# A change to a kernel

A Trainium2 kernel in raw Bass. Each change is traced through the code before it is run; then its result is given, and at the end why.

## The inputs

From the reference program:

~~~python
kernel_name = 'mk_xattn_ffn_d2_seqx_r4_b40b0f'
~~~

The reference program's inputs, by name, type and shape:

~~~text
x: float32 [2, 1024, 256]
ctx_1024: float32 [2, 77, 256]
mask_BxS2_bf1: bool [2, 77]
L0_xattn_Wq: float32 [256, 256]
L0_xattn_bq: float32 [256]
L0_xattn_Wk: float32 [256, 256]
L0_xattn_bk: float32 [256]
L0_xattn_Wv: float32 [256, 256]
L0_xattn_bv: float32 [256]
L0_xattn_Wo: float32 [256, 256]
L0_xattn_bo: float32 [256]
L0_xattn_rk_table: float32 [257, 16]
L0_xattn_rv_table: float32 [257, 16]
L0_ffn_router_weight: float32 [8, 256]
L0_ffn_router_bias: float32 [8]
L0_ffn_gate_up_proj: float32 [8, 256, 1024]
L0_ffn_gate_up_bias: float32 [8, 1024]
L0_ffn_down_proj: float32 [8, 512, 256]
L0_ffn_down_bias: float32 [8, 256]
L1_xattn_ln_x_g: float32 [256]
L1_xattn_ln_x_b: float32 [256]
L1_xattn_ln_l_g: float32 [256]
L1_xattn_ln_l_b: float32 [256]
L1_xattn_qn_g: float32 [64]
L1_xattn_kn_g: float32 [64]
L1_xattn_Wq: float32 [256, 1024]
L1_xattn_Wkv: float32 [256, 2048]
L1_xattn_Wout: float32 [1024, 256]
L1_xattn_bout: float32 [256]
L1_ffn_Wg: float32 [256, 8]
L1_ffn_W1: float32 [8, 256, 1024]
L1_ffn_b1: float32 [8, 1024]
L1_ffn_W2: float32 [8, 1024, 256]
L1_ffn_b2: float32 [8, 256]
~~~

## The kernel

This version passes the check below. Parts that the changes do not touch are left out, as marked.

~~~python
from contextlib import ExitStack, contextmanager
import concourse.bass as bass
from concourse import mybir
import numpy as np
F32 = mybir.dt.float32
F32R = mybir.dt.float32r
BF16 = mybir.dt.bfloat16
I32 = mybir.dt.int32
U32 = mybir.dt.uint32
U8 = mybir.dt.uint8
ALU = mybir.AluOpType
ACT = mybir.ActivationFunctionType
AX = mybir.AxisListType
P = 128
BATCH, SEQ, E = 2, 1024, 256
CTX = 77
TOKENS = BATCH * SEQ
TILES = TOKENS // P
EC = E // P
# ... lines 20 to 22 left out
REACH = 128
GROUP = P // D0
HEAD_GROUPS = H0 // GROUP
BAND = CTX + P - 1
V0 = D0 + 1
NEAR = 2
BANK = 512
NE = 8
TOPK = 2
SLOT_COLS = TOPK * TILES
BLOCKS = TOPK * TOKENS // P + NE
DUMP = TOPK * TOKENS
H1, D1 = 16, 64
KEYS = SEQ + CTX
KT_TILES = SEQ // P + 1
PAIRS = H1 // 2
# ... lines 39 to 45 left out
        self.engine, self.sem, self.n = engine, sem, 0
# ... lines 47 to 52 left out
def layer_norm(nc, name, src, dst, ident, dstT=None, gain=None, shift=None, store=None):
    with phase(nc) as ctx:
        sb = lambda n, s, d=F32: ctx.enter_context(nc.sbuf_tensor(f"{name}_{n}", s, d))
        sem = lambda n: nc.alloc_semaphore(f"{name}_{n}")
# ... lines 57 to 61 left out
        turned = [ctx.enter_context(nc.psum_tensor(f"{name}_turned{i}", [P, EC, P], F32)) for i in range(4)]
# ... lines 63 to 95 left out
        def _(act):
            for t in range(TILES if dstT is not None else 0):
# ... lines 98 to 101 left out
                else:
                    for c in range(EC):
                        ins = nc.scalar.activation(dstT[:, c, cols], turned[t % 4][:, c, :], ACT.Identity,
                                                   bias=shift[:, c:c + 1], scale=gain[:, c:c + 1])
# ... lines 106 to 130 left out
def layer0_attention(nc, I, xres, ident):
    with phase(nc) as ctx:
        sb = lambda n, s, d=F32: ctx.enter_context(nc.sbuf_tensor(f"a0_{n}", s, d))
        sem = lambda n: nc.alloc_semaphore(f"a0_{n}")
# ... lines 135 to 147 left out
        with ExitStack() as c2:
            sb2 = lambda n, s, d=F32: c2.enter_context(nc.sbuf_tensor(f"a0p_{n}", s, d))
# ... lines 150 to 153 left out
            W = {n: sb2(n, [P, EC, E]) for n in ("Wq", "Wk", "Wv")}
            ctxT = sb2("ctxT", [P, EC, BATCH * CTX])
# ... lines 156 to 167 left out
            step, bias_ready, tails = sem2("step"), sem2("bias_ready"), sem2("tails")
# ... lines 169 to 211 left out
                            ins = nc.tensor.matmul(pq[i % 4][:, :], W["Wq"][:, c, g * P:(g + 1) * P],
                                                   xnT[:, c, n * BANK:(n + 1) * BANK], start=c == 0, stop=c == EC - 1)
                        ins.then_inc(q_done, 1)
            @block.scalar
            def _(act):
# ... lines 217 to 221 left out
                for g in range(EC):
                    for n in range(TOKENS // BANK):
                        i = g * (TOKENS // BANK) + n
                        act.wait_ge(q_done, i + 1)
                        nc.scalar.activation(QT[:, g, n * BANK:(n + 1) * BANK], pq[i % 4][:, :], ACT.Identity,
                                             bias=bqs[:, g:g + 1], scale=D0 ** -0.5).then_inc(q_out, 1)
# ... lines 228 to 258 left out
        GB = GROUP // 2
        SB = H0 // GB
# ... lines 261 to 266 left out
        peak = sb("peak", [P, 2, H0])
        prob = sb("prob", [P, 3, CTX, H0])
        near_prob = sb("near_prob", [P, NN, CTX, H0])
        band_prob = sb("band_prob", [P, 2, BAND, H0])
        probT = sb("probT", [P, 2, GROUP, P])
        rsum = sb("rsum", [P, H0])
        O = sb("O", [P, H0, D0])
        OT = sb("OT", [P, EC, P])
        yb = sb("yb", [P, E])
        ps = ctx.enter_context(nc.psum_tensor("a0_ps", [P, SB, BANK], F32))
        pt = ctx.enter_context(nc.psum_tensor("a0_pt", [P, GROUP, P], F32))
        po = ctx.enter_context(nc.psum_tensor("a0_po", [P, H0, V0], F32))
        py = ctx.enter_context(nc.psum_tensor("a0_py", [P, BANK], F32))
# ... lines 280 to 284 left out
        o_out, ot_done, ot_out, y_done, y_out = (sem(n) for n in ("o_out", "ot_done", "ot_out", "y_done", "y_out"))
        step = sem("step")
# ... lines 287 to 295 left out
        ahead = [range(until[i - 1] if i else 1, until[i]) for i in range(TILES)]
# ... lines 297 to 323 left out
        def _(pe):
# ... lines 325 to 346 left out
            for i, t in enumerate(value_order):
# ... lines 348 to 351 left out
                for r, blocks in enumerate(rounds(t)):
# ... lines 353 to 356 left out
                    for j, (h, c) in enumerate(blocks):
                        if c is None:
                            ins = nc.tensor.transpose(pt[0:CTX, j, :], prob_of(t)[:, :, h], ident[:, :])
                        else:
                            rows = slice(c * (BAND // 2), (c + 1) * (BAND // 2))
# ... lines 362 to 368 left out
                    for j, (h, c) in enumerate(blocks):
                        rhs = vones[:, far, b, h, :] if c is None else rv[:, near_tiles.index(t) % NEAR, c, :]
                        rows = CTX if c is None else BAND // 2
# ... lines 372 to 386 left out
        def _(act):
# ... lines 388 to 403 left out
            for i, t in enumerate(value_order):
                for j in ahead[i]:
                    soft(j)
                for r, blocks in enumerate(rounds(t)):
# ... lines 408 to 410 left out
                    rows = CTX if blocks[0][1] is None else BAND // 2
# ... lines 412 to 416 left out
        def _(dve):
            s = Steps(dve, step)
            def shift(i):
                t = soft_order[i]
                dve.wait_ge(s_done, i + 1)
                src = ps[:, :, 0:GB * CTX].rearrange("p b (h k) -> p b h k", h=GB)
                if t in near_tiles:
# ... lines 424 to 429 left out
                    src = biased[:, :, :].rearrange("p (b h) k -> p b h k", b=SB)
# ... lines 431 to 452 left out
def route(nc, name, I, layer, xnT, lists):
    with phase(nc) as ctx:
        sb = lambda n, s, d=F32: ctx.enter_context(nc.sbuf_tensor(f"{name}_{n}", s, d))
        sem = lambda n: nc.alloc_semaphore(f"{name}_{n}")
# ... lines 457 to 460 left out
        before = sb("before", [P, P])
# ... lines 462 to 471 left out
        first = sb("first", [P, TILES])
# ... lines 473 to 481 left out
        part = sb("part", [P, 2, SLOT_COLS], I32)
# ... lines 483 to 497 left out
        loaded, step, shifted, exps = sem("loaded"), sem("step"), sem("shifted"), sem("exps")
# ... lines 499 to 533 left out
        def _(dve):
# ... lines 535 to 573 left out
            src, k = 0, 1
            while k < SLOT_COLS:
# ... lines 576 to 578 left out
                src, k = 1 - src, 2 * k
# ... lines 580 to 585 left out
            src, k = 0, 1
            while k < NE:
# ... lines 588 to 590 left out
                src, k = 1 - src, 2 * k
# ... lines 592 to 627 left out
def experts(nc, name, layer, ident, lists, xn_rows, y_rows, up, down, bup, bdown, weights_ready, ff):
# ... lines 629 to 633 left out
    with phase(nc) as ctx:
        sb = lambda n, s, d=F32: ctx.enter_context(nc.sbuf_tensor(f"{name}_{n}", s, d))
        sem = lambda n: nc.alloc_semaphore(f"{name}_{n}")
        ps = lambda n, s: ctx.enter_context(nc.psum_tensor(f"{name}_{n}", s, F32))
# ... lines 638 to 647 left out
        py = ps("py", [P, BANK])
# ... lines 649 to 652 left out
        step, gate_ready, sig_ready = sem("step"), sem("gate_ready"), sem("sig_ready")
        block = ctx.enter_context(nc.Block())
        def steps(engine, body):
# ... lines 656 to 721 left out
        def _(act):
# ... lines 723 to 727 left out
            def body(s, q, first, last):
# ... lines 729 to 736 left out
                if not isinstance(s, int) or s < BLOCKS:
# ... lines 738 to 740 left out
                    else:
# ... lines 742 to 744 left out
                        nc.scalar.activation(sig[:, :], h[:, q, 0:ff], ACT.Sigmoid, scale=1.702).then_inc(sig_ready, 1)
            steps(act, body)
        @block.vector
        def _(dve):
            v = nc.vector
            dve.wait_ge(weights_ready[0], weights_ready[1])
            def body(s, q, first, last):
# ... lines 752 to 768 left out
                if layer == 0 and (not isinstance(s, int) or s < BLOCKS):
# ... lines 770 to 772 left out
                    v.tensor_tensor(a[:, q, :], h[:, q, 0:ff], sig[:, :], ALU.mult).then_inc(step, 1)
                    dve.wait_ge(step, s * 2 + 2)
                    v.scalar_tensor_tensor(a[:, q, :], h[:, q, ff:], 1.0, a[:, q, :], ALU.add, ALU.mult).then_inc(a_done, 1)
            steps(dve, body)
def combine(nc, name, gates, y_rows, xres):
    with phase(nc) as ctx:
        got = [ctx.enter_context(nc.sbuf_tensor(f"{name}_got{i}", [P, TOPK, E], F32)) for i in range(4)]
        loaded = [nc.alloc_semaphore(f"{name}_loaded{i}") for i in range(4)]
        added, half = nc.alloc_semaphore(f"{name}_added"), nc.alloc_semaphore(f"{name}_half")
        rows = y_rows[0:DUMP, :].rearrange("(k t p) e -> t p k e", k=TOPK, p=P)
        block = ctx.enter_context(nc.Block())
        @block.sync
        def _(sp):
            for t in range(TILES):
                if t >= 4:
                    sp.wait_ge(added, t - 3)
                sp.dma_start(got[t % 4][:, :, :], rows[t]).then_inc(loaded[t % 4], 16)
        @block.vector
        def _(dve):
            for t in range(TILES):
                dve.wait_ge(loaded[t % 4], 16 * (t // 4 + 1))
                nc.vector.scalar_tensor_tensor(xres[:, t, :], got[t % 4][:, 0, :], gates[:, 0, t:t + 1], xres[:, t, :],
                                               ALU.mult, ALU.add).then_inc(half, 1)
                dve.wait_ge(half, t + 1)
                nc.vector.scalar_tensor_tensor(xres[:, t, :], got[t % 4][:, 1, :], gates[:, 1, t:t + 1], xres[:, t, :],
                                               ALU.mult, ALU.add).then_inc(added, 1)
def mixture(nc, I, xres, ident, layer):
# ... lines 800 to 806 left out
    y_rows = nc.dram_tensor(f"{name}_y_rows", [DUMP + BLOCKS * P, E], F32).ap()
    with phase(nc) as ctx:
        gates = ctx.enter_context(nc.sbuf_tensor(f"{name}_gates", [P, TOPK, TILES], F32))
        with ExitStack() as c2:
# ... lines 811 to 816 left out
            with nc.Block() as block:
                @block.sync
                def _(sp):
                    for e in range(NE):
                        sp.dma_start(up[:, e], I[wup][e].rearrange("(c p) n -> p c n", p=P)).then_inc(weights_loaded, 16)
                    sp.dma_start(bup[:, :, :].rearrange("p e n -> p (e n)"),
                                 I[wbup].to_broadcast([P, NE * E * 4])).then_inc(weights_loaded, 16)
                    sp.dma_start(bdown[:, :, :].rearrange("p e n -> p (e n)"),
                                 I[wbdown].to_broadcast([P, NE * E])).then_inc(weights_loaded, 16)
            with ExitStack() as c3:
                xn = c3.enter_context(nc.sbuf_tensor(f"{name}_xn", [P, TILES, E], F32))
                xnT = c3.enter_context(nc.sbuf_tensor(f"{name}_xnT", [P, EC, TOKENS], F32))
                layer_norm(nc, f"{name}ln", xres, xn, ident, xnT, store=xn_rows)
                route(nc, f"{name}r", I, layer, xnT, lists)
            down = sb("down", [P, NE, FC, E])
            with nc.Block() as block:
                @block.sync
                def _(sp):
                    for e in range(NE):
                        sp.dma_start(down[:, e], I[wdown][e].rearrange("(c p) n -> p c n", p=P)).then_inc(weights_loaded, 16)
            experts(nc, f"{name}e", layer, ident, lists, xn_rows, y_rows, up, down, bup, bdown,
                    (weights_loaded, 16 * (2 * NE + 2)), ff)
        combine(nc, f"{name}c", gates, y_rows, xres)
class Pair:
    def __init__(self, g, b, hp, parity):
        self.g, self.b, self.hp, self.parity = g, b, hp, parity
    def next(self):
# ... lines 844 to 870 stand in the diff
            for r in range(2):
                body(Pair(i * 2 + (b * PAIRS + r), b, i * 2 + r, r))
        for hp in (PAIRS - 2, PAIRS - 1):
            body(Pair(b * PAIRS + hp, b, hp, hp % 2))
def layer1_attention(nc, I, xres, ident):
    with phase(nc) as outer:
        o_rows = nc.dram_tensor("a1_o_rows", [TOKENS, H1 * D1], F32).ap()
        attn = outer.enter_context(ExitStack())
        sb = lambda n, s, d=F32: attn.enter_context(nc.sbuf_tensor(f"a1_{n}", s, d))
        sem = lambda n: nc.alloc_semaphore(f"a1_{n}")
        latT = sb("latT", [P, EC, TOKENS])
        ctxT = sb("ctxT", [P, EC, BATCH * CTX])
        Wq = sb("Wq", [P, EC, H1 * D1])
        Wkv = sb("Wkv", [P, EC, 2 * H1 * D1])
        valid = sb("valid", [CTX, BATCH])
        gamma = sb("gamma", [P, 1])
        with ExitStack() as c2:
            sb2 = lambda n, s, d=F32: c2.enter_context(nc.sbuf_tensor(f"a1n_{n}", s, d))
# ... lines 889 to 900 left out
            var, expo, rstd = sb2("var", [CTX, BATCH]), sb2("expo", [CTX, BATCH]), sb2("rstd", [CTX, BATCH])
            cn = sb2("cn", [CTX, BATCH, E])
            pc = c2.enter_context(nc.psum_tensor("a1_pc", [P, EC, BATCH, 128], F32))
            loaded, step, expo_set, var_done, rstd_done = (sem2(n) for n in ("loaded", "step", "expo_set", "var_done", "rstd_done"))
            cn_done, pc_done, ctxT_done, gamma_done = (sem2(n) for n in ("cn_done", "pc_done", "ctxT_done", "gamma_done"))
            with nc.Block() as block:
                @block.sync
                def _(sp):
                    for dst, src in ((lng, "ln_l_g"), (lnb, "ln_l_b"), (cng, "ln_x_g"), (cnb, "ln_x_b")):
                        sp.dma_start(dst[:, :], I[f"L1_xattn_{src}"]).then_inc(loaded, 16)
                    sp.dma_start(qg[:, :], I["L1_xattn_qn_g"]).then_inc(loaded, 16)
                    sp.dma_start(kg[:, :], I["L1_xattn_kn_g"]).then_inc(loaded, 16)
                    sp.dma_start(mask[:, :, :].rearrange("p b k -> p (b k)"),
                                 I["mask"].to_broadcast([P, BATCH * CTX])).then_inc(loaded, 16)
                    sp.dma_start(maskT[:, :], I["maskT"]).then_inc(loaded, 16)
                    sp.dma_start(c[:, :, :], I["ctx"].rearrange("b k e -> k b e")).then_inc(loaded, 16)
                    sp.dma_start(Wq[:, :, :], I["L1_xattn_Wq"].rearrange("(c p) n -> p c n", p=P)).then_inc(loaded, 16)
                    sp.dma_start(Wkv[:, :, :], I["L1_xattn_Wkv"].rearrange("(c p) n -> p c n", p=P)).then_inc(loaded, 16)
                    sp.wait_ge(loaded, 176)
                @block.gpsimd
                def _(pool):
# ... lines 922 to 924 left out
                    nc.gpsimd.tensor_tensor(rstd[:, :], var[:, :], expo[:, :], ALU.pow).then_inc(rstd_done, 1)
                @block.vector
                def _(dve):
# ... lines 928 to 938 left out
                    v.tensor_scalar(var[:, :], moments[:, :, 1], LN_EPS, None, ALU.add).then_inc(var_done, 1)
                    dve.wait_ge(rstd_done, 1)
                    for b in range(BATCH):
                        v.tensor_scalar(cn[:, b, :], c[:, b, :], moments[:, b, 0:1], rstd[:, b:b + 1],
                                        ALU.subtract, ALU.mult).then_inc(cn_done, 1)
                @block.tensor
                def _(pe):
                    pe.wait_ge(cn_done, BATCH)
                    for b in range(BATCH):
                        for e in range(EC):
                            ins = nc.tensor.transpose(pc[:, e, b, 0:CTX], cn[:, b, e * P:(e + 1) * P], ident[0:CTX, 0:CTX])
                    ins.then_inc(pc_done, 1)
                @block.scalar
                def _(act):
                    act.wait_ge(loaded, 176)
                    act.wait_ge(pc_done, 1)
                    for e in range(EC):
                        nc.scalar.activation(ctxT[:, e, :].rearrange("p (b k) -> p b k", b=BATCH), pc[:, e, :, 0:CTX],
                                             ACT.Identity, bias=cnb[:, e:e + 1], scale=cng[:, e:e + 1])
            layer_norm(nc, "a1lat", xres, lat, ident)
            layer_norm(nc, "a1ln", lat, lat2, ident, latT, gain=lng, shift=lnb)
            with nc.Block() as block:
                @block.vector
                def _(dve):
# ... lines 963 to 965 left out
                    for e in range(EC):
                        x = ctxT[:, e, :].rearrange("p (b k) -> p b k", b=BATCH)
                        y = stand_in[:, e, :].rearrange("p (b k) -> p b k", b=BATCH)
                        first = latT[:, e, :].rearrange("p (b s) -> p b s", b=BATCH)[:, :, 0:1].to_broadcast([P, BATCH, CTX])
                        s.mark(v.tensor_tensor(x, x, maskf[:, :, :], ALU.mult))
                        s.after(v.tensor_tensor(y, first, maskn[:, :, :], ALU.mult))
                        s.after(v.tensor_tensor(x, x, y, ALU.add))
        W2 = KEYS + 1
        S = SEQ // P
        KHL = sb("KHL", [P, 2, 2, 2, W2], F32R)
        QHL = sb("QHL", [P, 2, 2, SEQ], F32R)
        V1 = sb("V1", [P, 2, KT_TILES, 2, D1 + 1])
        knat, qnat = sb("knat", [P, KT_TILES, P]), sb("qnat", [P, S, P])
        ksq, qsq = sb("ksq", [P, KT_TILES, P]), sb("qsq", [P, S, P])
        kvar, qvar = sb("kvar", [P, KT_TILES * 2]), sb("qvar", [P, S * 2])
        kinv, qinv = sb("kinv", [P, KT_TILES * 2]), sb("qinv", [P, S * 2])
# ... lines 982 to 988 stand in the diff
        part_peak = sb("part_peak", [P, 2, 3])
# ... lines 990 to 996 stand in the diff
        khigh, qhigh, qlow, bank_filled, part_peaked, peaked = (
            sem(n) for n in ("khigh", "qhigh", "qlow", "bank_filled", "part_peaked", "peaked"))
        exped, turned, turned_act, turned_dve, weighed, rsum_done, o_out = (
            sem(n) for n in ("exped", "turned", "turned_act", "turned_dve", "weighed", "rsum_done", "o_out"))
        o_stored = [sem(f"o_stored{i}") for i in range(2)]
        NSET = 6
        block = attn.enter_context(nc.Block())
        @block.sync
        def _(sp):
# ... lines 1006 to 1012 stand in the diff
                sp.dma_start(rows[:, :, cols], O[:, pair.parity, :, :]).then_inc(o_stored[pair.parity], 16)
            all_pairs(sp, body)
            for i in range(2):
                sp.wait_ge(o_stored[i], 16 * BATCH * PAIRS // 2 + 16)
        @block.gpsimd
        def _(pool):
            g_ = nc.gpsimd
            g_.memset(expo[:, :], -0.5).then_inc(set_up, 1)
            g_.memset(knat[:, KT_TILES - 1, :], 0.0).then_inc(set_up, 1)
            for p in range(2):
                for h in range(2):
                    g_.memset(V1[:, p, 0:S, h, D1:D1 + 1], 1.0).then_inc(set_up, 1)
# ... lines 1025 to 1042 stand in the diff
                        for d in range(2):
                            ins = g_.tensor_tensor(dup[:, :, h, d, :], src, scale, ALU.mult)
                    ins.then_inc(scaled, 1)
            body(Pair(0, 0, 0, 0), True)
# ... lines 1047 to 1224 stand in the diff
                n = pair.g * 2 + (j + 1)
                dve.wait_ge(squared, n)
# ... lines 1227 to 1264 stand in the diff
            sb3 = lambda n, s, d=F32: c3.enter_context(nc.sbuf_tensor(f"a1o_{n}", s, d))
            sem3 = lambda n: nc.alloc_semaphore(f"a1o_{n}")
            OC = H1 * D1 // P
            Wout, bout = sb3("Wout", [P, OC, E]), sb3("bout", [P, E])
            o = sb3("o", [P, 4, H1 * D1])
            oT = sb3("oT", [P, 2, OC, P])
            yb = sb3("yb", [P, 2, E])
            pT = [c3.enter_context(nc.psum_tensor(f"a1o_pT{i}", [P, OC, P], F32)) for i in range(2)]
            py = [c3.enter_context(nc.psum_tensor(f"a1o_py{i}", [P, BANK], F32)) for i in range(2)]
            w_loaded, t_done, t_out, y_done, y_out, added = (sem3(n) for n in ("w_loaded", "t_done", "t_out", "y_done", "y_out", "added"))
            o_loaded = [sem3(f"o_loaded{i}") for i in range(4)]
            with nc.Block() as block:
                @block.sync
                def _(sp):
                    sp.dma_start(Wout[:, :, :], I["L1_xattn_Wout"].rearrange("(c p) n -> p c n", p=P)).then_inc(w_loaded, 16)
                    sp.dma_start(bout[:, :], I["L1_xattn_bout"].to_broadcast([P, E])).then_inc(w_loaded, 16)
                    for t in range(TILES):
# ... lines 1282 to 1285 left out
                def _(pe):
                    def project(t):
                        pe.wait_ge(t_out, t + 1)
                        if t >= 2:
                            pe.wait_ge(y_out, t - 1)
                        for c in range(OC):
                            ins = nc.tensor.matmul(py[t % 2][:, 0:E], oT[:, t % 2, c, :], Wout[:, c, :],
                                                   start=c == 0, stop=c == OC - 1)
                        ins.then_inc(y_done, 1)
                    pe.wait_ge(w_loaded, 32)
                    for t in range(TILES):
# ... lines 1297 to 1299 left out
                        for c in range(OC):
                            ins = nc.tensor.transpose(pT[t % 2][:, c, :], o[:, t % 4, c * P:(c + 1) * P], ident[:, :])
# ... lines 1302 to 1306 left out
                def _(act):
                    for t in range(TILES):
# ... lines 1309 to 1311 left out
                        nc.scalar.activation(oT[:, t % 2, :, :], pT[t % 2][:, :, :], ACT.Copy).then_inc(t_out, 1)
# ... lines 1313 to 1328 left out
def lay_out(inputs):
# ... lines 1330 to 1339 left out
    rows = np.clip(np.arange(BAND)[None, :] - (P - 1) - P * np.arange(NEAR)[:, None], -REACH, REACH) + REACH
# ... lines 1341 to 1364 left out
def program(nc, I, out):
    with ExitStack() as ctx:
        xres = ctx.enter_context(nc.sbuf_tensor("xres", [P, TILES, E], F32))
        ident = ctx.enter_context(nc.sbuf_tensor("ident", [P, P], F32))
# ... lines 1369 to 1383 left out
~~~

## The check

Each version is built for the chip and then run in the instruction-level simulator with its race detector on. The run must end, and the outputs must be finite and agree with the reference within bounds. A version can fail by a data race, a semaphore race, a deadlock, NaN or inf, wrong values, a read of memory that it has not written, or a refusal by the build. The simulator fills memory that was never written with NaN and refuses most reads of bytes that still belong to an earlier tile.

## Change 1, to the kernel above

~~~diff
--- before.py
+++ after.py
@@ -844,27 +844,16 @@
         if isinstance(self.g, int):
             return Pair(self.g + 1, *divmod(self.g + 1, PAIRS), 1 - self.parity) if self.g + 1 < BATCH * PAIRS else None
         return Pair(self.g + 1, self.b, self.hp + 1, 1 - self.parity)
-PREPARE = ["K", "Q", "V", "K0", "K1", "Q0", "Q1"]
-ORDER = ["K", 0, 1, "Q", 2, 3, "V", 4, 5, 6, 7, "K0", 8, 9, "K1", 10, 11, "Q0", 12, "Q1", 13, 14, 15]
 UNITS = 2 * (SEQ // P)
-BY_ACT, BY_DVE = ("K", "Q", "V"), ("K0", "K1", "Q0", "Q1")
-def order(pair):
-    last = isinstance(pair.g, int) and pair.g == BATCH * PAIRS - 1
-    return [t for t in ORDER if isinstance(t, int)] if last else ORDER
-def ahead(pair, k, by):
-    k += by
-    if k >= len(order(pair)):
-        k -= len(order(pair))
-        pair = pair.next()
-        if pair is None:
-            return None
-    step = order(pair)[k]
-    return pair if isinstance(step, int) else pair.next(), step, (len(PREPARE) + pair.parity * len(ORDER) + k) % 2
-def prepared(pair, step):
-    return pair.g * len(PREPARE) + (PREPARE.index(step) + 1)
-def freed(pair, step):
-    by = BY_DVE if step in BY_DVE else BY_ACT
-    return pair.g * len(by) + (by.index(step) + 1)
+PIECES = ["Ka", "Kb", "c", "Qa", "Qb", "Va", "K0a", "K0b", "Kc", "K1a", "K1b", "Q0a", "Q1a", "Q0b", "Q1b", "Vb"]
+PROJECTED = ["Ka", "Kb", "c", "Qa", "Qb", "Va", "Vb"]
+KEY_TURNS = ["K0a", "K0b", "Kc", "K1a", "K1b"]
+QUERY_TURNS = ["Q0a", "Q1a", "Q0b", "Q1b"]
+TURNS = KEY_TURNS + QUERY_TURNS
+def count(pair, step, steps):
+    return pair.g * len(steps) + (steps.index(step) + 1)
+def ahead(pair, u, by):
+    return (pair, u + by) if u + by < UNITS else (pair.next(), u + by - UNITS)
 def all_pairs(engine, body):
     for b in range(BATCH):
         with engine.Fori(0, PAIRS // 2 - 1) as i:
@@ -982,7 +971,7 @@
         expo = sb("expo", [P, KT_TILES * 2])
         kdup = sb("kdup", [P, KT_TILES, 2, 2, D1])
         qdup = sb("qdup", [P, S, 2, 2, D1])
-        qgam = sb("qgam", [P, SEQ])
+        qgam = sb("qgam", [P, BANK])
         npeak = sb("npeak", [P, 2])
         prob = sb("prob", [P, 2, KEYS])
         probT = sb("probT", [P, 2, KT_TILES, P])
@@ -990,7 +979,8 @@
         rsum = sb("rsum", [P, 2, 2])
         O = sb("O", [P, 2, S, P])
         slot = [attn.enter_context(nc.psum_tensor(f"a1_slot{i}", [P, 3 * BANK], F32)) for i in range(2)]
-        po = [attn.enter_context(nc.psum_tensor(f"a1_po{i}", [P, 2, D1 + 1], F32)) for i in range(2)]
+        side = attn.enter_context(nc.psum_tensor("a1_side", [P, BANK], F32))
+        po = attn.enter_context(nc.psum_tensor("a1_po", [P, 2, D1 + 1], F32))
         filled, act_freed, dve_freed = sem("filled"), sem("act_freed"), sem("dve_freed")
         set_up, padded, squared, meaned, powered, scaled, summed = (
             sem(n) for n in ("set_up", "padded", "squared", "meaned", "powered", "scaled", "summed"))
@@ -1006,7 +996,7 @@
             for i in range(2):
                 sp.sem_inc(o_stored[i], 16)
             def body(pair):
-                sp.wait_ge(o_out, pair.g * (UNITS // 2) + (UNITS // 2 + 2))
+                sp.wait_ge(o_out, pair.g * (UNITS // 2) + (UNITS // 2 + 1))
                 rows = o_rows[pair.b * SEQ:(pair.b + 1) * SEQ, :].rearrange("(t p) n -> p t n", p=P)
                 hp = pair.hp
                 cols = bass.ds(hp * P, P)
@@ -1025,18 +1015,18 @@
             pool.wait_ge(set_up, NSET)
             def body(pair, first):
                 n = pair.g
-                for nat, sq, step in ((knat, ksq, "K"), (qnat, qsq, "Q")):
-                    pool.wait_ge(act_freed, freed(pair, step))
+                for nat, sq, step in ((knat, ksq, "c"), (qnat, qsq, "Qb")):
+                    pool.wait_ge(act_freed, count(pair, step, PROJECTED))
                     if not first:
                         pool.wait_ge(meaned, n * 2)
                     g_.tensor_tensor(sq[:, :, :], nat[:, :, :], nat[:, :, :], ALU.mult).then_inc(squared, 1)
-                for j, (nat, dup, var, inv, last) in enumerate(((knat, kdup, kvar, kinv, "K1"), (qnat, qdup, qvar, qinv, "Q1"))):
+                for j, (nat, dup, var, inv, last) in enumerate(((knat, kdup, kvar, kinv, "K1b"), (qnat, qdup, qvar, qinv, "Q1b"))):
                     tiles = nat.shape[1]
                     pool.wait_ge(meaned, n * 2 + (j + 1))
                     g_.tensor_tensor(inv[:, :], var[:, :], expo[:, 0:2 * tiles], ALU.pow).then_inc(powered, 1)
                     pool.wait_ge(powered, n * 2 + (j + 1))
                     if not first:
-                        pool.wait_ge(filled, prepared(Pair(pair.g - 1, 0, 0, 0), last))
+                        pool.wait_ge(filled, count(Pair(pair.g - 1, 0, 0, 0), last, PIECES))
                     for h in range(2):
                         src = nat[:, :, h * D1:(h + 1) * D1]
                         scale = inv[:, :].rearrange("p (t h) -> p t h", h=2)[:, :, h:h + 1].to_broadcast([P, tiles, D1])
@@ -1047,178 +1037,193 @@
             body(Pair(1, 0, 0, 0), False)
             with pool.Fori(2, BATCH * PAIRS) as g:
                 body(Pair(g, 0, 0, 0), False)
+        HALF = S // 2
         @block.tensor
         def _(pe):
             t_ = nc.tensor
-            def await_read(pair, step):
-                if isinstance(step, int):
-                    n = pair.g * UNITS + (step + 1)
-                    pe.wait_ge(turned_act, n)
-                    pe.wait_ge(turned_dve, n)
+            def project(out, x, W, hp):
+                for c in range(EC):
+                    ins = t_.matmul(out, x[:, c, :], W[:, c, bass.ds(hp, P)], start=c == 0, stop=c == EC - 1)
+                return ins
+            def piece(pair, step):
+                k = PIECES.index(step)
+                if k or not (isinstance(pair.g, int) and pair.g == 0):
+                    before = PIECES[k - 1]
+                    owner = pair if k else Pair(pair.g - 1, 0, 0, 0)
+                    if before in PROJECTED:
+                        pe.wait_ge(act_freed, count(owner, before, PROJECTED))
+                    else:
+                        pe.wait_ge(dve_freed, count(owner, before, TURNS))
+                b, hp = pair.b, pair.hp
+                ctx = ctxT[:, :, b * CTX:(b + 1) * CTX]
+                lo = HALF if step.endswith("b") else 0
+                if step == "c":
+                    project(side[0:CTX, 0:P], ctx, Wkv, hp * P)
+                    ins = project(side[0:CTX, P:2 * P], ctx, Wkv, hp * P + H1 * D1)
+                elif step in PROJECTED:
+                    W, off = {"K": (Wkv, 0), "V": (Wkv, H1 * D1), "Q": (Wq, 0)}[step[0]]
+                    for j in range(HALF):
+                        t = b * S + lo + j
+                        ins = project(side[:, j * P:(j + 1) * P], latT[:, :, t * P:(t + 1) * P], W, hp * P + off)
                 else:
-                    pe.wait_ge(dve_freed if step in BY_DVE else act_freed, freed(pair, step))
-            def fill(pair, step, sl):
-                out = slot[sl]
-                b = pair.b
-                if step in BY_ACT:
-                    W, off = {"K": (Wkv, 0), "V": (Wkv, H1 * D1), "Q": (Wq, 0)}[step]
-                    hp = pair.hp
-                    for j in range(S if step == "Q" else KT_TILES):
-                        lhs = latT[:, :, b * SEQ + j * P:b * SEQ + (j + 1) * P] if j < S else ctxT[:, :, b * CTX:(b + 1) * CTX]
-                        for c in range(EC):
-                            ins = t_.matmul(out[0:P if j < S else CTX, j * P:(j + 1) * P], lhs[:, c, :],
-                                            W[:, c, bass.ds(hp * P + off, P)], start=c == 0, stop=c == EC - 1)
-                    ins.then_inc(filled, 1)
-                elif step in BY_DVE:
-                    h = int(step[1])
                     pe.wait_ge(scaled, pair.g * 2 + (1 if step[0] == "K" else 2))
                     dup = kdup if step[0] == "K" else qdup
-                    for j in range(S):
-                        ins = t_.transpose(out[:, j * P:(j + 1) * P], dup[:, j, h, :, :].rearrange("p a d -> p (a d)"), ident[:, :])
-                    if step[0] == "K":
-                        ins = t_.transpose(out[:, SEQ:KEYS], dup[0:CTX, S, h, :, :].rearrange("p a d -> p (a d)"),
-                                           ident[0:CTX, 0:CTX])
-                    ins.then_inc(filled, 1)
-                else:
-                    t, h = divmod(step, 2)
-                    if step == 0:
-                        pe.wait_ge(dve_freed, freed(pair, "K1"))
-                        pe.wait_ge(qlow, pair.g * 2 + 2)
-                    q = QHL[:, pair.parity, h, t * P:(t + 1) * P]
-                    for lo, hi in ((0, BANK), (BANK, SEQ), (SEQ, W2)):
-                        for part in range(2):
-                            ins = t_.matmul(out[:, lo:hi], q, KHL[:, pair.parity, h, part, lo:hi],
-                                            start=part == 0, stop=part == 1)
-                        ins.then_inc(bank_filled, 1)
-            def turn(pair, u, sl):
+                    if step == "Kc":
+                        for h in range(2):
+                            ins = t_.transpose(side[:, h * CTX:(h + 1) * CTX], dup[0:CTX, S, h, :, :].rearrange("p a d -> p (a d)"),
+                                               ident[0:CTX, 0:CTX])
+                    else:
+                        h = int(step[1])
+                        for j in range(HALF):
+                            ins = t_.transpose(side[:, j * P:(j + 1) * P], dup[:, lo + j, h, :, :].rearrange("p a d -> p (a d)"),
+                                               ident[:, :])
+                ins.then_inc(filled, 1)
+            def score(pair, u):
+                out = slot[u % 2]
+                t, h = divmod(u, 2)
+                if u == 0:
+                    pe.wait_ge(dve_freed, count(pair, "K1b", TURNS))
+                if u in (0, 1, 2 * HALF, 2 * HALF + 1):
+                    pe.wait_ge(qlow, count(pair, QUERY_TURNS[u % 2 + (2 if u >= 2 * HALF else 0)], QUERY_TURNS))
+                q = QHL[:, pair.parity, h, t * P:(t + 1) * P]
+                for lo, hi in ((0, BANK), (BANK, SEQ), (SEQ, W2)):
+                    for part in range(2):
+                        ins = t_.matmul(out[:, lo:hi], q, KHL[:, pair.parity, h, part, lo:hi],
+                                        start=part == 0, stop=part == 1)
+                    ins.then_inc(bank_filled, 1)
+            def turn(pair, u):
+                out = slot[u % 2]
                 pe.wait_ge(exped, pair.g * UNITS + (u + 1))
                 for j in range(S):
-                    ins = t_.transpose(slot[sl][:, j * P:(j + 1) * P], prob[:, u % 2, j * P:(j + 1) * P], ident[:, :])
+                    ins = t_.transpose(out[:, j * P:(j + 1) * P], prob[:, u % 2, j * P:(j + 1) * P], ident[:, :])
                     if j == BANK // P - 1:
                         ins.then_inc(turned, 1)
-                t_.transpose(slot[sl][0:CTX, SEQ:SEQ + P], prob[:, u % 2, SEQ:KEYS], ident[:, :]).then_inc(turned, 1)
+                t_.transpose(out[0:CTX, SEQ:SEQ + P], prob[:, u % 2, SEQ:KEYS], ident[:, :]).then_inc(turned, 1)
+            def await_copies(pair, u):
+                pe.wait_ge(turned_act, pair.g * UNITS + (u + 1))
+                pe.wait_ge(turned_dve, pair.g * UNITS + (u + 1))
             def weigh(pair, u):
-                n = pair.g * UNITS + (u + 1)
                 t, h = divmod(u, 2)
-                pe.wait_ge(turned_act, n)
-                pe.wait_ge(turned_dve, n)
+                if u == 0:
+                    pe.wait_ge(act_freed, count(pair, "Vb", PROJECTED))
+                await_copies(pair, u)
                 if h == 0:
                     pe.wait_ge(o_out, pair.g * S + (t + 1))
                 for j in range(KT_TILES):
                     rows = P if j < S else CTX
-                    ins = t_.matmul(po[t % 2][:, h, :], probT[0:rows, u % 2, j, :], V1[0:rows, pair.parity, j, h, :],
+                    ins = t_.matmul(po[:, h, :], probT[0:rows, u % 2, j, :], V1[0:rows, pair.parity, j, h, :],
                                     start=j == 0, stop=j == S)
                 ins.then_inc(weighed, 1)
             start = Pair(0, 0, 0, 0)
+            for step in PIECES:
+                piece(start, step)
             pe.wait_ge(padded, 10)
-            for k, step in enumerate(PREPARE):
-                if k >= 2:
-                    await_read(start, PREPARE[k - 2])
-                fill(start, step, k % 2)
-            for k in range(2):
-                await_read(start, PREPARE[k - 2])
-                fill(*ahead(start, 0, k))
+            score(start, 0)
+            score(start, 1)
             def body(pair):
-                for k, step in enumerate(order(pair)):
-                    if isinstance(step, int):
-                        turn(pair, step, ahead(pair, k, 0)[2])
-                        if step > 0:
-                            weigh(pair, step - 1)
-                    if ahead(pair, k, 2):
-                        await_read(*ahead(pair, k, 0)[0:2])
-                        fill(*ahead(pair, k, 2))
-                    if step == UNITS - 1:
-                        weigh(pair, step)
+                after = pair.next()
+                for u in range(UNITS):
+                    turn(pair, u)
+                    if after:
+                        piece(after, PIECES[u])
+                    if u > 0:
+                        weigh(pair, u - 1)
+                    nxt = ahead(pair, u, 2)
+                    if nxt[0]:
+                        await_copies(pair, u)
+                        score(*nxt)
+                weigh(pair, UNITS - 1)
             all_pairs(pe, body)
         @block.scalar
         def _(act):
             a_ = nc.scalar
-            def read(pair, step, sl):
-                act.wait_ge(filled, prepared(pair, step))
-                src = slot[sl]
+            def piece(pair, step):
+                if step in QUERY_TURNS:
+                    return
+                act.wait_ge(filled, count(pair, step, PIECES))
                 first = isinstance(pair.g, int) and pair.g == 0
-                if step in BY_ACT:
-                    tiles = S if step == "Q" else KT_TILES
-                    view = src[:, 0:tiles * P].rearrange("p (t h d) -> p t h d", h=2, d=D1)
-                    if step == "V":
-                        V = V1[:, pair.parity]
-                        ok = valid[:, pair.b:pair.b + 1]
-                        if first:
-                            act.wait_ge(set_up, NSET)
-                        a_.activation(V[:, 0:S, :, 0:D1], view[:, 0:S], ACT.Copy)
-                        a_.activation(V[0:CTX, S, :, D1], ok.to_broadcast([CTX, 2]), ACT.Copy)
-                        a_.activation(V[0:CTX, S, :, 0:D1], view[0:CTX, S], ACT.Identity, scale=ok).then_inc(act_freed, 1)
-                        return
-                    nat = knat if step == "K" else qnat
+                lo = HALF if step.endswith("b") else 0
+                half = side[:, :].rearrange("p (t h d) -> p t h d", h=2, d=D1)
+                V = V1[:, pair.parity]
+                K = knat[:, :, :].rearrange("p t (h d) -> p t h d", h=2)
+                Q = qnat[:, :, :].rearrange("p t (h d) -> p t h d", h=2)
+                if step in ("Ka", "Qa"):
                     if first:
                         act.wait_ge(set_up, NSET)
                     else:
-                        act.wait_ge(scaled, pair.g * 2 - (1 if step == "K" else 0))
-                    nat = nat[:, :, :].rearrange("p t (h d) -> p t h d", h=2)
-                    ins = a_.activation(nat[:, 0:S], view[:, 0:S], ACT.Copy)
-                    if tiles > S:
-                        ins = a_.activation(nat[0:CTX, S], view[0:CTX, S], ACT.Copy)
-                    ins.then_inc(act_freed, 1)
-                elif step in ("K0", "K1"):
-                    a_.activation(KHL[:, pair.parity, int(step[1]), 0, 0:KEYS], src[:, 0:KEYS], ACT.Copy).then_inc(khigh, 1)
-            def exponentials(pair, u, sl):
+                        act.wait_ge(scaled, pair.g * 2 - (1 if step == "Ka" else 0))
+                if step == "c":
+                    ok = valid[:, pair.b:pair.b + 1]
+                    a_.activation(K[0:CTX, S], half[0:CTX, 0], ACT.Copy)
+                    a_.activation(V[0:CTX, S, :, D1], ok.to_broadcast([CTX, 2]), ACT.Copy)
+                    a_.activation(V[0:CTX, S, :, 0:D1], half[0:CTX, 1], ACT.Identity, scale=ok).then_inc(act_freed, 1)
+                elif step in PROJECTED:
+                    dst = {"K": K, "Q": Q}[step[0]][:, lo:lo + HALF] if step[0] != "V" else V[:, lo:lo + HALF, :, 0:D1]
+                    a_.activation(dst, half, ACT.Copy).then_inc(act_freed, 1)
+                elif step == "Kc":
+                    a_.activation(KHL[:, pair.parity, :, 0, SEQ:KEYS], side[:, 0:2 * CTX].rearrange("p (h k) -> p h k", h=2),
+                                  ACT.Copy).then_inc(khigh, 1)
+                else:
+                    a_.activation(KHL[:, pair.parity, int(step[1]), 0, lo * P:lo * P + BANK], side[:, :], ACT.Copy).then_inc(khigh, 1)
+            def exponentials(pair, u):
                 act.wait_ge(peaked, pair.g * UNITS + (u + 1))
-                a_.activation(prob[:, u % 2, :], slot[sl][:, 0:KEYS], ACT.Exp, bias=npeak[:, u % 2:u % 2 + 1]).then_inc(exped, 1)
-            def copy(pair, u, sl):
+                a_.activation(prob[:, u % 2, :], slot[u % 2][:, 0:KEYS], ACT.Exp, bias=npeak[:, u % 2:u % 2 + 1]).then_inc(exped, 1)
+            def copy(pair, u):
                 act.wait_ge(turned, (pair.g * UNITS + u) * 2 + 1)
-                a_.activation(probT[:, u % 2, 0:BANK // P, :], slot[sl][:, 0:BANK].rearrange("p (t q) -> p t q", q=P),
+                a_.activation(probT[:, u % 2, 0:BANK // P, :], slot[u % 2][:, 0:BANK].rearrange("p (t q) -> p t q", q=P),
                               ACT.Copy).then_inc(turned_act, 1)
             start = Pair(0, 0, 0, 0)
-            for k, step in enumerate(PREPARE):
-                read(start, step, k % 2)
-            assert ORDER[0] == "K" and ORDER[1] == 0
-            read(*ahead(start, 0, 0))
+            for step in PIECES:
+                piece(start, step)
+            exponentials(start, 0)
             def body(pair):
-                for k, step in enumerate(order(pair)):
-                    if isinstance(step, int):
-                        copy(*ahead(pair, k, 0))
-                    nxt = ahead(pair, k, 1)
-                    if nxt and isinstance(nxt[1], int):
+                after = pair.next()
+                for u in range(UNITS):
+                    copy(pair, u)
+                    nxt = ahead(pair, u, 1)
+                    if nxt[0]:
                         exponentials(*nxt)
-                    nxt = ahead(pair, k, 2)
-                    if nxt and not isinstance(nxt[1], int):
-                        read(*nxt)
+                    if after:
+                        piece(after, PIECES[u])
             all_pairs(act, body)
         @block.vector
         def _(dve):
             v = nc.vector
-            dve.sem_inc(o_out, 2)
+            dve.sem_inc(o_out, 1)
             for p in range(2):
                 for h in range(2):
                     for part in range(2):
                         v.memset(KHL[:, p, h, part, KEYS:W2].bitcast(F32), 0.0).then_inc(padded, 1)
             for i in range(2):
                 v.memset(slot[i][:, 2 * BANK:], 0.0).then_inc(padded, 1)
-            def read(pair, step, sl):
-                src = slot[sl]
-                if isinstance(step, int):
-                    n = (pair.g * UNITS + step) * 3
-                    part = part_peak[:, step % 2, :]
-                    for i, (lo, hi) in enumerate(((0, BANK), (BANK, SEQ), (SEQ, KEYS))):
-                        dve.wait_ge(bank_filled, n + (i + 1))
-                        v.tensor_reduce(part[:, i:i + 1], src[:, lo:hi], AX.X, ALU.max).then_inc(part_peaked, 1)
-                    dve.wait_ge(part_peaked, n + 3)
-                    v.tensor_reduce(npeak[:, step % 2:step % 2 + 1], part, AX.X, ALU.max, negate=True).then_inc(peaked, 1)
-                elif step in ("K0", "K1"):
-                    h = int(step[1])
-                    dve.wait_ge(khigh, pair.g * 2 + (h + 1))
-                    k = KHL[:, pair.parity, h]
-                    v.tensor_tensor(k[:, 1, 0:KEYS], src[:, 0:KEYS], k[:, 0, 0:KEYS], ALU.subtract).then_inc(dve_freed, 1)
-                elif step in ("Q0", "Q1"):
-                    h = int(step[1])
-                    q = QHL[:, pair.parity, h]
-                    dve.wait_ge(filled, prepared(pair, step))
-                    if h or not (isinstance(pair.g, int) and pair.g == 0):
-                        dve.wait_ge(qlow, pair.g * 2 + h)
-                    v.tensor_scalar(qgam[:, :], src[:, 0:SEQ], gamma[:, 0:1], None, ALU.mult).then_inc(dve_freed, 1)
-                    dve.wait_ge(dve_freed, freed(pair, step))
-                    v.tensor_copy(q[:, :], qgam[:, :]).then_inc(qhigh, 1)
-                    dve.wait_ge(qhigh, pair.g * 2 + (h + 1))
+            def peak(pair, u):
+                n = (pair.g * UNITS + u) * 3
+                part = part_peak[:, u % 2, :]
+                for i, (lo, hi) in enumerate(((0, BANK), (BANK, SEQ), (SEQ, KEYS))):
+                    dve.wait_ge(bank_filled, n + (i + 1))
+                    v.tensor_reduce(part[:, i:i + 1], slot[u % 2][:, lo:hi], AX.X, ALU.max).then_inc(part_peaked, 1)
+                dve.wait_ge(part_peaked, n + 3)
+                v.tensor_reduce(npeak[:, u % 2:u % 2 + 1], part, AX.X, ALU.max, negate=True).then_inc(peaked, 1)
+            def piece(pair, step):
+                lo = BANK if step.endswith("b") else 0
+                if step in KEY_TURNS:
+                    dve.wait_ge(khigh, count(pair, step, KEY_TURNS))
+                    if step == "Kc":
+                        K, src = KHL[:, pair.parity, :, :, SEQ:KEYS], side[:, 0:2 * CTX].rearrange("p (h k) -> p h k", h=2)
+                        v.tensor_tensor(K[:, :, 1], src, K[:, :, 0], ALU.subtract).then_inc(dve_freed, 1)
+                    else:
+                        K = KHL[:, pair.parity, int(step[1]), :, lo:lo + BANK]
+                        v.tensor_tensor(K[:, 1], side[:, :], K[:, 0], ALU.subtract).then_inc(dve_freed, 1)
+                elif step in QUERY_TURNS:
+                    n = count(pair, step, QUERY_TURNS)
+                    q = QHL[:, pair.parity, int(step[1]), lo:lo + BANK]
+                    dve.wait_ge(filled, count(pair, step, PIECES))
+                    if step != QUERY_TURNS[0] or not (isinstance(pair.g, int) and pair.g == 0):
+                        dve.wait_ge(qlow, n - 1)
+                    v.tensor_scalar(qgam[:, :], side[:, :], gamma[:, 0:1], None, ALU.mult).then_inc(dve_freed, 1)
+                    dve.wait_ge(dve_freed, count(pair, step, TURNS))
+                    v.tensor_copy(q, qgam[:, :]).then_inc(qhigh, 1)
+                    dve.wait_ge(qhigh, n)
                     v.tensor_tensor(q[D1:, :], qgam[D1:, :], q[D1:, :], ALU.subtract).then_inc(qlow, 1)
             def sums(pair, j):
                 sq, var = ((ksq, kvar), (qsq, qvar))[j]
@@ -1227,38 +1232,39 @@
                 v.tensor_reduce(var[:, :], sq[:, :, :].rearrange("p t (h d) -> p (t h) d", h=2), AX.X, ALU.add).then_inc(summed, 1)
                 dve.wait_ge(summed, n)
                 v.tensor_scalar(var[:, :], var[:, :], 1.0 / D1, 1e-16, ALU.mult, ALU.max).then_inc(meaned, 1)
-            def copy(pair, u, sl):
+            def copy(pair, u):
                 dve.wait_ge(turned, (pair.g * UNITS + u) * 2 + 2)
-                v.tensor_copy(probT[:, u % 2, BANK // P:, :], slot[sl][:, BANK:SEQ + P].rearrange("p (t q) -> p t q", q=P)
+                v.tensor_copy(probT[:, u % 2, BANK // P:, :], slot[u % 2][:, BANK:SEQ + P].rearrange("p (t q) -> p t q", q=P)
                               ).then_inc(turned_dve, 1)
             def normalise(pair, t):
                 dve.wait_ge(weighed, pair.g * UNITS + (2 * t + 2))
-                v.reciprocal(rsum[:, t % 2, :], po[t % 2][:, :, D1]).then_inc(rsum_done, 1)
+                v.reciprocal(rsum[:, t % 2, :], po[:, :, D1]).then_inc(rsum_done, 1)
                 dve.wait_ge(rsum_done, pair.g * S + (t + 1))
                 if t == 0:
                     dve.wait_ge(o_stored[pair.parity], (pair.g - pair.parity) * 8 + 16)
-                v.tensor_tensor(O[:, pair.parity, t, :].rearrange("p (h d) -> p h d", h=2), po[t % 2][:, :, 0:D1],
+                v.tensor_tensor(O[:, pair.parity, t, :].rearrange("p (h d) -> p h d", h=2), po[:, :, 0:D1],
                                 rsum[:, t % 2, :].unsqueeze(2).to_broadcast([P, 2, D1]), ALU.mult).then_inc(o_out, 1)
             start = Pair(0, 0, 0, 0)
             sums(start, 0)
             sums(start, 1)
-            for k, step in enumerate(PREPARE):
-                read(start, step, k % 2)
-            for k in range(2):
-                read(*ahead(start, 0, k))
+            for step in PIECES:
+                piece(start, step)
+            peak(start, 0)
+            peak(start, 1)
             def body(pair):
                 after = pair.next()
-                for k, step in enumerate(order(pair)):
-                    if isinstance(step, int):
-                        copy(*ahead(pair, k, 0))
-                        if step and step % 2 == 0:
-                            normalise(pair, step // 2 - 1)
-                        if after and step in (2, 7):
-                            sums(after, int(step == 7))
-                    if ahead(pair, k, 2):
-                        read(*ahead(pair, k, 2))
-                    if step == UNITS - 1:
-                        normalise(pair, S - 1)
+                for u in range(UNITS):
+                    copy(pair, u)
+                    if u and u % 2 == 0:
+                        normalise(pair, u // 2 - 1)
+                    nxt = ahead(pair, u, 2)
+                    if nxt[0]:
+                        peak(*nxt)
+                    if after:
+                        piece(after, PIECES[u])
+                        if PIECES[u] in ("Qa", "Va"):
+                            sums(after, int(PIECES[u] == "Va"))
+                normalise(pair, S - 1)
             all_pairs(dve, body)
         attn.close()
         with ExitStack() as c3:
~~~

### Trace

1. Hunks in order.
 - Helpers: `ORDER`, `freed` and `prepared` go; 16 `PIECES`, 7 `PROJECTED`, 9 `TURNS`, `count` and a new `ahead` arrive.
 - `qgam` shrinks from SEQ to BANK columns.
 - PSUM: two `po` tensors become `side` (one bank) plus one `po`.
 - sync: the `o_out` threshold drops by 1.
 - gpsimd: waits move to `"c"`, `"Qb"`, `"K1b"`, `"Q1b"`.
 - tensor: `piece` writes only `side`; `score` and `turn` use `slot[u % 2]`.
 - scalar and vector: `piece` reads `side`; `dve.sem_inc(o_out, 1)`; one `po`.

2. PSUM space: two slots of 3 banks make 6, `side` 512 fp32 = 2048 B makes 7, `po` 2·65·4 = 520 B lies in the eighth. The Trainium skill gives 8 banks of 2 KiB. Each score chunk (0:512, 512:1024, 1024:1102) stays within one bank, and four 128-column pieces fill `side` exactly. SBUF only shrinks.

3. Does every writer of `side` wait for its last reader? The PE waits on the piece before: `count(owner, before, PROJECTED)` on `act_freed` or `count(owner, before, TURNS)` on `dve_freed`.
 - Pair 0: Kb waits act_freed 1; K0a (after Va) waits act_freed 6; Kc waits dve_freed 2; Q0a waits 5; Vb waits dve_freed 9.
 - Pair 1: Ka takes `PIECES[-1]`, Vb of pair 0, act_freed 7. Pair 15's Ka waits 14·7+7 = 105.
 - The orders of `PROJECTED` and `TURNS` match their order in `PIECES`, so each count names the right increment.
 - Key pieces have two readers, ACT and DVE. DVE waits `khigh`, incremented by ACT's copy, before the subtraction that increments `dve_freed`, so that one count covers both and the two never read the bank together. Query pieces have DVE alone: ACT returns.

4. Are the bytes of `side` all written before they are read? "c" writes rows 0:77, columns 0:256, and ACT reads `half[0:CTX, 0]` and `half[0:CTX, 1]`, those same columns. Kc writes 2·77 = 154 columns on 128 partitions and both readers take `side[:, 0:2 * CTX]`. Other pieces write all 512 columns. Successive `start` groups share the bank, but each finishes before the next begins; the Trainium skill says first_mm clears bits, not data. The suspicion about lost partial sums has no open group to act on.

5. Shapes and values.
 - Tile index `b * S + lo + j`: Kb of batch 1 covers tiles 12..15, and 16 tiles exist.
 - ACT writes `knat` tiles 4..7 for Kb and key columns `lo * P` = 512 to 1024; DVE's own `lo` is BANK, the same range.
 - `dst` and `half` are both [128, 4, 2, 64].
 - For Kc, `K[:, :, 1]` is [128, 2, 77], matching `src`.
 - `q[D1:, :]` and `qgam[D1:, :]` both start at partition 64. Each instruction has legal memories; gpsimd touches no PSUM.

6. `knat` and `V1` lifetimes: ACT's Ka for pair g waits `scaled` 2g-1 (the K product of g-1), Qa waits 2g. Pair 0 waits `set_up` 6; the memsets number 1+1+4 = 6. Pool squares K after act_freed 7g+3 and Q after 7g+5, which name c and Qb, the last writers. `V1` of one parity is rewritten by c of pair g+1 in body(g), u=2; ACT first waits `filled` from a piece issued after weigh(g-1, 15), and the Trainium skill says matmuls complete in program order. `kdup` waits `filled` for K1b of the previous pair, `qdup` for Q1b; Kc precedes K1b.

7. Does a score read unfinished Q or K? `score(.., 0)` waits `dve_freed` for K1b and `qlow` for Q0a; u=1 Q1a; u=8 index 2, Q0b; u=9 index 3, Q1b. Units 2..7 use tiles 1..3, in the a halves already awaited; units 10..15 use tiles 5..7. For `qgam`, DVE waits `qlow` n-1 before overwriting it, and `dve_freed`, then `qhigh`, between its dependent steps. The next pair's `KHL` and `QHL` use the other parity, and a `filled` wait orders their writers after pair g-1's scores.

8. Slots and probabilities: turn(u) follows `exped`, itself after `peaked`, so both readers of the scores are done. score(u+2) follows `await_copies(pair, u)`. `probT[u % 2]` is rewritten after `turned` of u, issued after weigh(u-2). `prob` for u+1 waits peaked(u+1), behind score(u+1), issued after turn(u-1). The slots' columns 1102..1151 come from the memset; `padded` 10 = 8+2 precedes the first score. Once turn has copied 0:512, ACT reads bank 0 while the PE writes banks 1 and 2.

9. One `po`: weigh with h=0 for tile t waits `o_out` g·8 + t+1; the initial 1 plus g·8+t normalisations gives just that. Tile 0 of pair 0 passes on the initial 1; tile 7 of pair 15 waits 128. Sync waits g·8+9 = 1+8(g+1), all eight tiles. The second head's `start` clears only bits in a finished group.

10. Could the new in-line order deadlock?
 - Startup: PE issues Ka..Va, then K0a waits `scaled` 1. Pool needs act_freed 3 and 5, which ACT gives without DVE; `sums(start, 0)` and `sums(start, 1)` run first on DVE. This clears.
 - Middle, u=6: PE's K0a waits for pool, which needs Qb (u=4) and DVE's sums at u=3. Both are earlier. Sums 1 at u=5 needs Qb only.
 - Even u=14: DVE's normalise(6) waits weigh(13), behind PE's Q1b, which waits DVE's Q0b of u=13. No cycle. PE then scores the next pair's unit 0, needing Q0a from u=11.
 - u=15: weigh(14) waits normalise(6), already possible; DVE's peak waits the next pair's score 1, then normalise(7) waits weigh(15). The next pair's first weigh needs ACT's Vb from u=15, and normalise(7).
 - Last pair: `next()` is None, so pieces and scores 16 and 17 are skipped on all engines by the same tests.

11. Semaphore counts under loops: `filled` grows by 16 a pair, `khigh` 5, `qlow` 4, `dve_freed` 9, `act_freed` 7, each incremented by one engine in queue order. The shift across batches gives pair 7 → Pair(8, 1, 0, 0), parity 8 % 2 = 0, consistent.

12. Nothing found stays open. The riskiest new access is the PE overwriting the single `side` bank after a key piece read by two engines; `dve.wait_ge(khigh, count(pair, step, KEY_TURNS))` with the `dve_freed` wait closes it. The forecast is that the version passes, the residual risk lying in a cross-engine ordering over 16 pairs.

Verdict before the run: it passes the check (chance of passing: 85 in 100).

### Result

The version passed the check.

## Why change 1 passed

A near version failed with a data race:

~~~text
PsumBankConflict: PSUM bank conflict (core 0): PE WRITE(a1_po) and the earlier DVE READ(a1_po) both use PSUM bank 7, partitions 0-31, and nothing orders them: the earlier instruction is DVE instruction #759 and engine PE is only synchronized with DVE instructions through #757.
Prior Instruction I-11358 : DVE TensorTensor wait:S[a1_o_stored0]>=R[DVE_tmp_11355] out=[dt.float32@a1_O_set:[[2048, 128], [1, 128]]] in=[dt.float32@a1_po_set:[[260, 128], [65, 2], [1, 64]], dt.float32@a1_rsum_set:[[4, 128], [1, 2], [0, 64]]] op=AluOpType.mult  update:S[a1_o_out]++1
[cut]
~~~

From that version to this one (the hunks that bear on the fault; one other is left out):

~~~diff
--- before.py
+++ after.py
@@ -981,5 +981,5 @@
         slot = [attn.enter_context(nc.psum_tensor(f"a1_slot{i}", [P, 3 * BANK], F32)) for i in range(2)]
         side = attn.enter_context(nc.psum_tensor("a1_side", [P, BANK], F32))
-        po = attn.enter_context(nc.psum_tensor("a1_po", [P, 2, 2, D1 + 1], F32))
+        po = attn.enter_context(nc.psum_tensor("a1_po", [P, 2, D1 + 1], F32))
         filled, act_freed, dve_freed = sem("filled"), sem("act_freed"), sem("dve_freed")
         set_up, padded, squared, meaned, powered, scaled, summed = (
@@ -1112,5 +1112,5 @@
                 for j in range(KT_TILES):
                     rows = P if j < S else CTX
-                    ins = t_.matmul(po[:, t % 2, h, :], probT[0:rows, u % 2, j, :], V1[0:rows, pair.parity, j, h, :],
+                    ins = t_.matmul(po[:, h, :], probT[0:rows, u % 2, j, :], V1[0:rows, pair.parity, j, h, :],
                                     start=j == 0, stop=j == S)
                 ins.then_inc(weighed, 1)
@@ -1190,5 +1190,5 @@
         def _(dve):
             v = nc.vector
-            dve.sem_inc(o_out, 2)
+            dve.sem_inc(o_out, 1)
             for p in range(2):
                 for h in range(2):
@@ -1238,11 +1238,10 @@
                               ).then_inc(turned_dve, 1)
             def normalise(pair, t):
-                out = po[:, t % 2]
                 dve.wait_ge(weighed, pair.g * UNITS + (2 * t + 2))
-                v.reciprocal(rsum[:, t % 2, :], out[:, :, D1]).then_inc(rsum_done, 1)
+                v.reciprocal(rsum[:, t % 2, :], po[:, :, D1]).then_inc(rsum_done, 1)
                 dve.wait_ge(rsum_done, pair.g * S + (t + 1))
                 if t == 0:
                     dve.wait_ge(o_stored[pair.parity], (pair.g - pair.parity) * 8 + 16)
-                v.tensor_tensor(O[:, pair.parity, t, :].rearrange("p (h d) -> p h d", h=2), out[:, :, 0:D1],
+                v.tensor_tensor(O[:, pair.parity, t, :].rearrange("p (h d) -> p h d", h=2), po[:, :, 0:D1],
                                 rsum[:, t % 2, :].unsqueeze(2).to_broadcast([P, 2, D1]), ALU.mult).then_inc(o_out, 1)
             start = Pair(0, 0, 0, 0)
~~~

The fragile place is the single `po` bank: PE's `weigh` overwrites it for each tile while DVE's `normalise` reads it. `pe.wait_ge(o_out, pair.g * S + (t + 1))` with `dve.sem_inc(o_out, 1)` keeps it right. The seed supplies 1, so tile t starts only after g·8 + t multiplications, which include tile t-1's. The reciprocal precedes that multiplication through `rsum_done`, so one count covers both DVE reads.

The near version kept two halves, `po[:, t % 2, h, :]`, in one tensor of 2·2·65·4 = 1040 B, hence in one 2 KiB bank, and seeded `o_out` with 2. Tile t then needed only g·8 + t - 1 multiplications, so tile 1 of a pair could start with none of that pair's done. The message fits: the DVE read is the TensorTensor carrying the `a1_o_stored0` wait, which only t == 0 issues, so the PE write is likely tile 1's. It names bank 7, though the halves were disjoint columns.

The deciding rule comes from the message and the Trainium skill's PSUM page: engines must be ordered per bank × quadrant, not per address.

The trace in hindsight. The forecast was right. Step 9 decided it: initial 1 plus g·8+t normalisations meets the wait exactly, and tile 7 of pair 15 recounts as 15·8+8 = 128. Step 2 had already put `po` alone in the eighth bank. The final step ranked `side` as the riskiest place; the near run shows `po` was at least as exposed, but step 9 had closed it. The run settles the deadlock doubts of step 10 and the 16-pair ordering doubt of step 12 for the simulator; the chip is not run.

To carry over. When a change alters how many PSUM accumulators share a bank, recount the seed of the freeing semaphore: two halves in one bank do not permit a lead of two tiles between a TensorE writer and a VectorE reader.
